# A change to a kernel

A Trainium2 kernel in raw Bass. Each change is traced through the code before it is run; then its result is given, and at the end why.

## The inputs

From the reference program:

~~~python
kernel_name = 'mk_flamingo_gated_d2_seqx_r4_a143e5'
~~~

The reference program's inputs, by name, type and shape:

~~~text
x: float32 [8, 256, 1024]
ctx_4096: float32 [8, 256, 1024]
g_xattn: float32 [2]
g_ffn: float32 [2]
L0_xattn_to_q_w: float32 [256, 256]
L0_xattn_to_q_b: float32 [256]
L0_xattn_to_k_w: float32 [256, 256]
L0_xattn_to_k_b: float32 [256]
L0_xattn_proj_k: float32 [1024, 128]
L0_xattn_merge_w: float32 [256, 256]
L0_xattn_merge_b: float32 [256]
L0_xattn_mlp_w1: float32 [512, 512]
L0_xattn_mlp_b1: float32 [512]
L0_xattn_bn_gamma: float32 [512]
L0_xattn_bn_beta: float32 [512]
L0_xattn_bn_mean: float32 [512]
L0_xattn_bn_var: float32 [512]
L0_xattn_mlp_w2: float32 [256, 512]
L0_xattn_mlp_b2: float32 [256]
L0_ffn_identity: float32 [1024, 1024]
L1_ffn_w_gate: float32 [512, 1024]
L1_ffn_s_wgate: float32 [512]
L1_ffn_w_up: float32 [512, 1024]
L1_ffn_s_wup: float32 [512]
L1_ffn_w_down: float32 [1024, 512]
L1_ffn_s_wdown: float32 [1024]
L1_ffn_inv_gate: float32 [1024]
L1_ffn_inv_up: float32 [1024]
L1_ffn_inv_inter: float32 [512]
~~~

## The kernel

This version passes the check below. Parts that the changes do not touch are left out, as marked.

~~~python
from contextlib import ExitStack
import concourse.bass as bass
from concourse import mybir
ALU = mybir.AluOpType
ACT = mybir.ActivationFunctionType
F32 = mybir.dt.float32
BF16 = mybir.dt.bfloat16
F16 = mybir.dt.float16
I32 = mybir.dt.int32
AX_X = mybir.AxisListType.X
AX_XY = mybir.AxisListType.XY
P = 128
BATCH, D, N = 8, 256, 1024
CH = D // P
HALF = 512
NT = N // P
HEADS, DH, LAND = 16, 16, 128
# ... lines 18 to 20 left out
BEATS = 16
# ... lines 22 to 31 left out
TILES = BATCH * D // P
# ... lines 33 to 37 left out
DK = P // HEADS1
KW = P + HEADS1
PRODUCTS = ((0, 0), (0, 1), (1, 0))
CHUNKS = ((0, 1, 2), (3, 4, 5), (6, 7))
def kept_tiles(nc, ctx):
    sb = lambda name, shape, dt=F32: ctx.enter_context(nc.sbuf_tensor(name, shape, dt))
    return {"IT": sb("IT", [P, 2, NT, N], F16), "WG": sb("WG", [P, 2, NT, INNER], F16), "WU": sb("WU", [P, 2, NT, INNER], F16),
# ... lines 45 to 51 stand in the diff
        def sem(name):
            return ctx.enter_context(nc.semaphore(name))
        q_dram = nc.dram_tensor("q_parts", (2, D, N), F16, kind="Internal").ap()
# ... lines 55 to 74 left out
        XW = sb("XW", [P, 2, CH, N], F16)
        XR = sb("XR", [P, 2, CH, N])
# ... lines 77 to 90 left out
        MU = sb("MU", [P, 2, HALF])
        SUMS = sb("SUMS", [P, HEADS * N // P])
        INV = sb("INV", [P, N])
# ... lines 94 to 99 stand in the diff
        WK = QKW[:, N // 2:N].rearrange("p (c d) -> p c d", c=CH)
        QS = IT
        CTXT = WG[:, 0].rearrange("p t i -> p (t i)").bitcast(F32).rearrange("p (c t k) -> p c t k", c=CH, t=NT)
        XP = WG[:, 1].rearrange("p t i -> p (t i)").rearrange("p (w c n) -> p w c n", w=2, c=CH)
        XIN = WD[:, 0].rearrange("p c n -> p (c n)").bitcast(F32).rearrange("p (c n) -> p c n", c=CH)
# ... lines 105 to 116 left out
        QF = XIN[:, 0, :].rearrange("p (a n) -> p a n", a=2)
        W1B = H[:, 0:CH, 0:HID]
        W1A = H[:, 0:CH, HID:N]
# ... lines 120 to 125 stand in the diff
        WQABS = XW[:, 1].rearrange("p c n -> p (c n)").bitcast(F32)[:, 0:D]
        def bank(name):
            return ctx.enter_context(nc.psum_tensor(name, [P, HALF], F32))
        ps = [bank(f"ps{i}") for i in range(2)]
        pm = [bank(f"pm{i}") for i in range(2)]
        pw = [bank(f"pw{i}") for i in range(2)]
        pv, pj = bank("pv"), bank("pj")
        eye_in = sem("eye_in"); proj_in = sem("proj_in"); wq_in = sem("wq_in"); wk_in = sem("wk_in"); qk_bias_in = sem("qk_bias_in"); w_loaded = sem("w_loaded"); vectors_in = sem("vectors_in"); k_bias = sem("k_bias"); setup_mm = sem("setup_mm")
        q_unit = sem("q_unit"); scales = sem("scales")
        x_in = sem("x_in"); ctx_in_s = sem("ctx_in_s"); xr_in = sem("xr_in")
        stats = sem("stats"); aggr = sem("aggr"); rstd = sem("rstd"); xn_done = sem("xn_done"); xn_high = sem("xn_high"); xn_low = sem("xn_low"); xw_done = sem("xw_done"); xw_high = sem("xw_high"); xw_low = sem("xw_low")
        ps_full = [sem(f"ps_full{i}") for i in range(2)]; ps_read = [sem(f"ps_read{i}") for i in range(2)]
        pm_full = [sem(f"pm_full{i}") for i in range(2)]; pm_read = [sem(f"pm_read{i}") for i in range(2)]
        pw_full = [sem(f"pw_full{i}") for i in range(2)]; pw_read = [sem(f"pw_read{i}") for i in range(2)]
        pv_full = sem("pv_full"); pv_read = sem("pv_read")
        pj_full = [sem(f"pj_full{i}") for i in range(2)]; pj_read = [sem(f"pj_read{i}") for i in range(2)]
        k_diag = sem("k_diag"); k_unit = sem("k_unit"); k_part = sem("k_part")
        msg_high = sem("msg_high"); msg_low = sem("msg_low"); h_high = sem("h_high"); h_low = sem("h_low")
# ... lines 144 to 146 left out
        nm_part = sem("nm_part"); nm_out = sem("nm_out"); nm_in = sem("nm_in")
        sums_in = sem("sums_in"); inverse = sem("inverse"); inv_out = sem("inv_out"); inv_in = sem("inv_in"); msg_scaled = sem("msg_scaled")
        mu_out = [sem(f"mu_out{i}") for i in range(2)]; msg_in = sem("msg_in")
        xr_ready = sem("xr_ready"); x1_out = sem("x1_out")
# ... lines 151 to 156 stand in the diff
        flat = lambda t: t.rearrange("p c n -> p (c n)")
        batch = lambda t, b: t[bass.ds(b, 1), :, :].rearrange("a (c p) n -> p (a c) n", p=P)
        COLUMN_SUMS, QUERY_BOUND, VALUE_BIAS, MERGED = 1, 2, 3, 4
# ... lines 160 to 169 left out
        STEPS = range(-2, BATCH + 2)
        AHEAD, CONSTS, SETUP = 4, 9, 0
# ... lines 172 to 177 stand in the diff
                uses += [(s + 2, *use) for use in (("source", 0), ("k", 0), ("q", 0), ("top", 0), ("q", 1), ("q", 2), ("q", 3))]
# ... lines 179 to 184 left out
            for use in uses:
                i = len(pj_place) % 2 if s < 0 else 0
                pj_place[use] = (i, filled[i])
# ... lines 188 to 197 stand in the diff
        lots = []
        for w, (src, dst) in enumerate(((ident_t, IT), (wg_t, WG), (wu_t, WU), (wd_t, WD))):
# ... lines 200 to 215 left out
        def _(sp):
# ... lines 217 to 301 left out
            def inverses(b):
                if here(b):
# ... lines 304 to 306 left out
                    sp.dma_start(inv_dram.rearrange("h (q c) -> (h q) c", c=HEADS * N // P), SUMS[:]).then_inc(inv_out, 16)
# ... lines 308 to 313 stand in the diff
            sp.dma_start(WK, rows(wk_t)).then_inc(wk_in, 16)
# ... lines 315 to 337 left out
        def _(pe):
            def mm(dst, l, r, first=True, last=True, **kw):
                return nc.tensor.matmul(dst, l, r, start=first, stop=last, **kw)
# ... lines 341 to 343 left out
            def column_sums():
# ... lines 345 to 348 left out
                last.then_inc(setup_mm, 1)
            def value_bias():
                pe.wait_ge(k_bias, CH)
# ... lines 352 to 358 stand in the diff
                    for c in range(CH):
                        last = mm(pw[g][:], WM[:, c, g * P:(g + 1) * P], W1B[:, c, :], c == 0, c == CH - 1)
                last.then_inc(setup_mm, 1)
# ... lines 362 to 549 left out
            for s in STEPS:
                for k in range(BEATS):
# ... lines 552 to 560 stand in the diff
                        setup_sums()
                    elif s == SETUP and k == 14:
# ... lines 563 to 566 left out
        def _(act):
# ... lines 568 to 570 left out
            def load_x(b):
                if here(b):
                    if b:
                        act.wait_ge(q_low, 4 * b)
                    act.dma_start(XIN, batch(x, b)).then_inc(x_in, 16)
            def load_xr(b):
# ... lines 577 to 582 stand in the diff
                    for half in range(2):
# ... lines 584 to 589 stand in the diff
                for dst, src in ((BK, bk), (BQ, bq)):
# ... lines 591 to 644 left out
            def relu(b, u):
                if here(b):
# ... lines 647 to 656 left out
                    nc.scalar.activation(H[:, o, half * HALF:(half + 1) * HALF], pw[i][:], ACT.Relu,
                                         bias=HBB[:, b, o:o + 1], scale=HSB[:, b, o:o + 1]).then_inc(pw_read[i], 1)
# ... lines 659 to 683 left out
            def beat(s, k):
# ... lines 685 to 697 left out
                if k in TURNS:
# ... lines 699 to 709 stand in the diff
            def bound_queries():
                dve.wait_ge(wq_in, 32)
                nc.vector.tensor_reduce(WQABS, WQ.rearrange("p c o -> p o c"), AX_X, ALU.add, apply_absolute_value=True).then_inc(q_unit, 1)
                nc.vector.tensor_reduce(QBOUND[:, 1:2], BQB, AX_X, ALU.max, apply_absolute_value=True).then_inc(q_unit, 1)
# ... lines 714 to 738 left out
            def value_bias():
                dve.wait_ge(setup_mm, VALUE_BIAS)
                nc.vector.tensor_copy(VBIAS[:], ps[0][:, 0:D]).then_inc(consts, 1)
            def fill_tiles():
                nc.vector.memset(VA[:].rearrange("p a h d -> p (a h d)"), 1.0).then_inc(consts, 1)
                nc.vector.memset(KE[:].rearrange("p a h e k -> p (a h e k)"), 0.0).then_inc(consts, 1)
# ... lines 745 to 752 stand in the diff
                nc.vector.tensor_reduce(TOPS[:, W2:W2 + 1], W2T.rearrange("p a b n -> p a (b n)"), AX_XY, ALU.max, apply_absolute_value=True).then_inc(w_set, 1)
                nc.vector.scalar_tensor_tensor(W1ABS[0], W1A, -1.0, W1A, ALU.mult, ALU.max).then_inc(w_set, 1)
                for g in range(CH):
                    nc.vector.tensor_copy(W1ABS[1][:, g, :], pw[g][:]).then_inc(w_set, 1)
# ... lines 757 to 760 left out
            def merged_constants():
# ... lines 762 to 788 left out
# ... lines 789 to 794 stand in the diff
                bank, done = projected("setup", "tops", 0)
                nc.vector.tensor_reduce(PTOP[:], bank[:].rearrange("p (i q) -> p i q", i=4), AX_X, ALU.max).then_inc(done, 1)
# ... lines 797 to 854 left out
            def norm_stats(b, c):
                if here(b):
                    if c == 0:
                        dve.wait_ge(x_in, 16 * (b + 1))
                    for k in range(2):
                        nc.vector.bn_stats(ST[:, c, k, :], XIN[:, c, k * HALF:(k + 1) * HALF]).then_inc(stats, 1)
            def norm_aggregate(b):
                if here(b):
                    for c in range(CH):
                        dve.wait_ge(stats, 4 * b + 2 * (c + 1))
                        nc.vector.memset(PACE[:, c:c + 1], 0.0)
                        nc.vector.bn_aggr(MV[:, b, c, :], ST[:, c, :, :].rearrange("p k s -> p (k s)")).then_inc(aggr, 1)
                    dve.wait_ge(aggr, (CH + 1) * b + CH)
                    nc.vector.tensor_scalar(VE[:, b], MV[:, b, :, 1], LN_EPS, X_SCALE ** -2.0, ALU.add, ALU.mult).then_inc(aggr, 1)
            def norm_apply(b):
                if here(b):
                    dve.wait_ge(rstd, b + 1)
                    for c in range(CH):
                        nc.vector.tensor_scalar(XIN[:, c, :], XIN[:, c, :], MV[:, b, c, 0:1], RSTD[:, b, c:c + 1], ALU.subtract, ALU.mult).then_inc(xn_done, 1)
# ... lines 874 to 1099 left out
            for s in STEPS:
                for k in range(BEATS):
                    if s == -2 and k == 1:
# ... lines 1103 to 1108 stand in the diff
                        merged_constants()
                    elif s == SETUP and k == 14:
# ... lines 1111 to 1121 left out
        def _(pool):
# ... lines 1123 to 1127 left out
            def fetch_again(i):
                if i < LOTS:
                    n = split_order[i]
                    if i == 0:
                        for use in (("source", 0), ("k", 0), ("q", 3)):
                            j, m = pj_place[(BATCH - 1, *use)]
                            pool.wait_ge(pj_read[j], m + 1)
# ... lines 1135 to 1140 stand in the diff
                    pool.dma_start(max_dram.rearrange("w p -> p w"), WMAX[:]).then_inc(max_out, 16)
                pool.wait_ge(max_out, 16)
                pool.dma_start(ALLMAX, max_dram.unsqueeze(0).to_broadcast([P, WEIGHTS, P])).then_inc(max_in, 16)
            def root(b):
                if here(b):
                    pool.wait_ge(aggr, (CH + 1) * (b + 1))
                    nc.gpsimd.tensor_tensor(RSTD[:, b], VE[:, b], MHALF[:, 0:CH], ALU.pow).then_inc(rstd, 1)
            def high_x(b, c):
                if here(b):
                    pool.wait_ge(xn_done, CH * b + c + 1)
# ... lines 1151 to 1164 left out
            pool.wait_ge(consts, 2)
            root(0)
            for c in range(CH):
                high_x(0, c)
# ... lines 1169 to 1175 stand in the diff
                    nc.gpsimd.tensor_copy(MH[:, half], MSG[:, :, half * HALF:(half + 1) * HALF]).then_inc(msg_high, 1)
# ... lines 1177 to 1209 left out
            for s in range(BATCH + 2):
                for k in range(BEATS):
                    if s == SETUP and k == 0:
# ... lines 1213 to 1223 stand in the diff
        def sem(name):
            return ctx.enter_context(nc.semaphore("t_" + name))
        SWG = sb("SWG", [P, INNER]); SWU = sb("SWU", [P, INNER]); SWD = sb("SWD", [P, N])
        IG = sb("IG", [P, N]); IU = sb("IU", [P, N]); II = sb("II", [P, INNER])
        BO = sb("BO", [P, P])
        GID = sb("GID", [P, 1])
        MHALF = sb("MHALF", [P, 1]); NMAGIC = sb("NMAGIC", [P, 1]); PMAGIC = sb("PMAGIC", [P, 1])
        XA = sb("XA", [P, 2, N])
# ... lines 1232 to 1240 stand in the diff
        XS = sb("XS", [P, 2, N]); QI = sb("QI", [P, 2, N], F16); QT = sb("QT", [P, 2, NT, P], F16)
        G = sb("G", [P, INNER]); U = sb("U", [P, INNER]); GU = sb("GU", [P, INNER]); EG = sb("EG", [P, INNER])
# ... lines 1243 to 1249 stand in the diff
            return [ctx.enter_context(nc.psum_tensor(f"t_{n}{i}", [P, HALF], F32)) for i in range(2)]
        pa, pb, pv, pw = pair("pa"), pair("pb"), pair("pv"), pair("pw")
        pa_full, pa_read = [[sem(f"pa_{k}{i}") for i in range(2)] for k in ("full", "read")]
        pb_full, pb_read = [[sem(f"pb_{k}{i}") for i in range(2)] for k in ("full", "read")]
        pv_full, pv_read = [[sem(f"pv_{k}{i}") for i in range(2)] for k in ("full", "read")]
# ... lines 1255 to 1265 stand in the diff
        eg_done = sem("eg_done"); gu_done = sem("gu_done"); silu = sem("silu"); inb = sem("inb"); xi_done = sem("xi_done")
        qin_done = sem("qin_done"); x4_done = sem("x4_done")
# ... lines 1268 to 1276 left out
        def fills():
            yield "pb", "x", 0, 2
# ... lines 1279 to 1285 stand in the diff
                    yield "pb", "gate", s - 1, 2
# ... lines 1287 to 1298 left out
        place, filled = {}, {"pa": 0, "pb": 0, "pv": 0, "pw": 0}
# ... lines 1300 to 1304 left out
        def _(sp):
            def load_x(t):
                if t >= 2:
                    for k in range(2):
# ... lines 1309 to 1331 stand in the diff
            for i in range(2):
                sp.wait_ge(out_dma[i], 16 * TILES // 2)
        @block.tensor
        def _(pe):
            def mm(dst, l, r, first=True, last=True, **kw):
                return nc.tensor.matmul(dst, l, r, start=first, stop=last, **kw)
            def take(read, banks, use, t, k=0):
                b, n = place[banks, use, t, k]
                if n:
                    pe.wait_ge(read[b], n)
                return b
            def wait_read(read, banks, use, t, ks):
                for k in ks:
                    b, n = place[banks, use, t, k]
                    pe.wait_ge(read[b], n + 1)
            def turn_over(dsts, reads, fulls, banks, use, t, src, n=NT):
                for k in range(n // 4):
                    b = take(reads, banks, use, t, k)
                    for j in range(4):
                        c = 4 * k + j
                        last = mm(dsts[b][:, j * P:(j + 1) * P], src[:, c * P:(c + 1) * P], EYE[:], is_transpose=True)
                    last.then_inc(fulls[b], 1)
            def turn_whole(dsts, reads, fulls, banks, use, t, src, n=NT):
                for k in range(n // 4):
                    b = take(reads, banks, use, t, k)
                    for j in range(4):
# ... lines 1358 to 1366 stand in the diff
            def identity(t, half):
                if half == 0:
                    pe.wait_ge(xt_high, 2 * (t + 1))
                    wait_read(pb_read, "pb", "x", t, (0, 1))
                b = take(pa_read, "pa", "a", t, half)
                for c in range(NT):
# ... lines 1373 to 1392 stand in the diff
                turn_over(pb, pb_read, pb_full, "pb", "t", t, WEIGHED)
# ... lines 1394 to 1407 left out
            def down(t):
                wait_read(pw_read, "pw", "qin", t, (0,))
                for half in range(2):
# ... lines 1411 to 1414 left out
                    last.then_inc(pw_full[b], 1)
            turn_x(0)
            for s in range(TILES + 2):
# ... lines 1418 to 1426 stand in the diff
                    turn_q(s - 1, GATE_OF)
# ... lines 1428 to 1441 left out
        def _(act):
            def copy_out(dst, src, full, read, banks, use, t, k=0):
                b, n = place[banks, use, t, k]
# ... lines 1445 to 1458 stand in the diff
                    for k in range(2):
                        b, n = place["pb", "x", t - 1, k]
                        act.wait_ge(pb_full[b], n + 1)
                nc.scalar.activation(XN[:], XA[:, t % 2, :], ACT.Identity, bias=NMR[:, XN_OF:XN_OF + 1], scale=RSTD[:, XN_OF:XN_OF + 1]).then_inc(xn_done, 1)
            def high_x(t):
# ... lines 1464 to 1466 left out
                for k in range(2):
# ... lines 1468 to 1479 stand in the diff
                    act.wait_ge(xs_done, 2 * t)
                nc.scalar.activation(XBF[:], XB[:, t % 2, :], ACT.Identity, bias=NMR[:, Q_OF:Q_OF + 1], scale=RSTD[:, Q_OF:Q_OF + 1]).then_inc(xbf_done, 1)
# ... lines 1482 to 1514 left out
            def gate_tanh(t):
                b, n = place["pw", "gate", t, 0]
                act.wait_ge(pw_read[b], n + 1)
                if t:
# ... lines 1519 to 1525 stand in the diff
                cur, prev, last = s < TILES, 1 <= s <= TILES, 2 <= s
                if prev:
# ... lines 1528 to 1535 stand in the diff
                    copy_inner(s - 2)
# ... lines 1537 to 1539 left out
                if cur:
                    exp_q(s)
# ... lines 1542 to 1548 stand in the diff
                if s + 1 < TILES:
                    high_x(s + 1)
        @block.gpsimd
        def _(pool):
# ... lines 1553 to 1573 left out
            for s in range(TILES + 2):
                cur, prev, last = s < TILES, 1 <= s <= TILES, 2 <= s
# ... lines 1576 to 1585 left out
        def _(dve):
# ... lines 1587 to 1596 left out
            def norm_shift(t, k):
                dve.wait_ge(rstd[k], t + 1)
                nc.vector.scalar_tensor_tensor(NMR[:, k:k + 1], MV[:, k, 0:1], -1.0, RSTD[:, k:k + 1], ALU.mult, ALU.mult).then_inc(nmr[k], 1)
            def stats_x(t):
                dve.wait_ge(x_in[t % 2], 16 * (t // 2 + 1))
# ... lines 1602 to 1624 stand in the diff
                nc.vector.tensor_scalar(SWU[:], SWU[:], UNIT[:, 2:3], 0.5, ALU.mult, ALU.mult).then_inc(units, 1)
                nc.vector.tensor_scalar(SWD[:], SWD[:], UNIT[:, 3:4], None, ALU.mult).then_inc(units, 1)
# ... lines 1627 to 1719 left out
            def add_e(t, half):
                if t:
                    dve.wait_ge(x4_done, t)
                c = slice(half * HALF, (half + 1) * HALF)
                b, n = place["pw", "down", t, half]
# ... lines 1725 to 1737 stand in the diff
                    add_b(s - 1)
# ... lines 1739 to 1742 left out
                    norm_shift(s - 1, Q_OF)
# ... lines 1744 to 1750 stand in the diff
                    scale_q(s - 1, UP_OF)
# ... lines 1752 to 1761 stand in the diff
# ... lines 1762 to 1779 left out
def kernel(**inputs):
    import numpy as np
    import concourse.bacc as bacc
# ... lines 1783 to 1789 stand in the diff
# ... lines 1790 to 1795 left out
        "w2_t": a["L0_xattn_mlp_w2"].T, "b2": a["L0_xattn_mlp_b2"],
        "ident_t": a["L0_ffn_identity"].T,
# ... lines 1798 to 1815 stand in the diff
~~~

## The check

Each version is built for the chip and then run in the instruction-level simulator with its race detector on. The run must end, and the outputs must be finite and agree with the reference within bounds. A version can fail by a data race, a semaphore race, a deadlock, NaN or inf, wrong values, a read of memory that it has not written, or a refusal by the build. The simulator fills memory that was never written with NaN and refuses most reads of bytes that still belong to an earlier tile. The race detector takes semaphore waits and drains, with what follows from them, as order. Queue order serves between TensorE's matmuls and transposes, except in the row-tile case below; on another engine it does not order a compute instruction's write after an earlier compute instruction's read, whatever the distance. It also counts as data races, when nothing orders them, two engines on one PSUM bank and 32-partition quadrant, reads included; two matmuls from different row tiles of one tiling mode into one bank and quadrant; and two Pool instructions in which different Q7 cores both read or both write the same 16 partitions, the cores being counted from each operand's start partition. A wait on an engine's compute instruction covers its earlier compute instructions. Most reads of SBUF or PSUM bytes last written under another tensor's name are refused, padding included.

## Change 1, to the kernel above

~~~diff
--- before.py
+++ after.py
@@ -45,7 +45,7 @@
             "WD": sb("WD", [P, 2, IC, N], F16), "UNIT": sb("UNIT", [P, WEIGHTS]), "GATE": sb("GATE", [P, 4]),
             "EYE": sb("EYE", [P, P]), "EYEH": sb("EYEH", [P, P], F16)}
 def attention_phase(nc, IT, WG, WU, WD, UNIT, GATE, EYE, EYEH, x, ctx_t, g_xattn, g_ffn, wq_t, bq, wk_t, bk, proj, wm_p, bm, w1a_t, w1b_t, b1,
-          bn_gamma, bn_beta, bn_mean, bn_var, w2_t, b2, eye, ident_t, wg_t, wu_t, wd_t, x1):
+          bn_gamma, bn_beta, bn_mean, bn_var, w2_t, b2, eye, ident_t, wg_t, wu_t, wd_t, ctx_in, blocks, kv_dram, x1):
     with ExitStack() as ctx:
         def sb(name, shape, dt=F32):
             return ctx.enter_context(nc.sbuf_tensor(name, shape, dt))
@@ -94,6 +94,7 @@
         MSG = sb("MSG", [P, CH, N]); H = sb("H", [P, HC, N]); HH = sb("HH", [P, HC, N], F16)
         ST = sb("ST", [P, CH, 2, 6]); MV = sb("MV", [P, BATCH, CH, 2]); VE = sb("VE", [P, BATCH, CH]); RSTD = sb("RSTD", [P, BATCH, CH])
         PACE = sb("PACE", [P, CH])
+        CMAX = sb("CMAX", [P, TILES]); CSUM = sb("CSUM", [P, TILES]); CINV = sb("CINV", [P, TILES])
         LOTMAX = sb("LOTMAX", [P, LOTS]); WMAX = sb("WMAX", [P, WEIGHTS])
         POW2 = sb("POW2", [P, WEIGHTS]); UP = sb("UP", [P, WEIGHTS])
         WQP = QKW[:, 0:N // 2].bitcast(F16).rearrange("p (t c d) -> p t c d", t=2, c=CH)
@@ -120,6 +121,12 @@
         WM = H[:, CH:HC, 0:D]
         WQ = H[:, CH:HC, D:2 * D]
         W2T = H[:, CH:HC, HID:N].rearrange("p a (b n) -> p a b n", b=2)
+        BO = SUMS[:]
+        CX = [XR[:, i // 2, i % 2, :] for i in range(4)]
+        CT = [MSG[:, i, :].rearrange("p (t c) -> p t c", t=NT) for i in range(2)]
+        CT += [HH[:, 2 * i:2 * i + 2, :].rearrange("p c n -> p (c n)").bitcast(F32).rearrange("p (t c) -> p t c", t=NT) for i in range(2)]
+        ET = [XW[:, i].rearrange("p c n -> p (c n)").bitcast(F32) for i in range(2)]
+        KV = [INV[:, P * i:P * (i + 1)] for i in range(8)]
         W1ABS = [MSG[:, :, i * HID:(i + 1) * HID] for i in range(2)]
         DIAGS = INV[:, 0:5 * P].rearrange("p (i q) -> p i q", i=5)
         BQB = XW[:, 0].rearrange("p c n -> p (c n)").bitcast(F32)[:, 0:D]
@@ -151,6 +158,7 @@
         lot_in = [sem(f"lot_in{i}") for i in range(2)]; again_in = [sem(f"again_in{i}") for i in range(2)]
         lot_max = sem("lot_max"); max_out = sem("max_out"); max_in = sem("max_in")
         w_scale = sem("w_scale"); w_high = sem("w_high"); w_low = sem("w_low")
+        c_in = [sem(f"c_in{i}") for i in range(2)]; c_max = sem("c_max"); c_exp = sem("c_exp"); c_inv = sem("c_inv"); kv_out = sem("kv_out")
         zeros = sem("zeros"); consts = sem("consts"); gates = sem("gates"); w_set = sem("w_set"); bn1 = sem("bn1"); bn2 = sem("bn2")
         rows = lambda t: t.rearrange("(c p) n -> p c n", p=P)
         cols = lambda t: t.rearrange("(c p) -> p c", p=P)
@@ -172,6 +180,10 @@
         TURNS = (BEATS - AHEAD, BEATS - AHEAD + 1)
         here = lambda b: 0 <= b < BATCH
         pj_place, pw_place, filled = {}, {}, [0, 0]
+        KV_FILLS, KV_BEAT = (2 * TILES, TILES), 6
+        def tile_at(s, k, first):
+            t, odd = divmod(BEATS * (s + 2) + k - KV_BEAT - first, 2)
+            return t if not odd and 0 <= t < TILES else None
         for s in STEPS:
             uses = []
             if here(s + 2):
@@ -188,10 +200,10 @@
                 filled[i] += 1
             if here(s - 2):
                 for u in range(2 * CH):
-                    pw_place[s - 2, 2, u] = (len(pw_place) % 2, len(pw_place) // 2)
+                    pw_place[s - 2, 2, u] = (len(pw_place) % 2, KV_FILLS[len(pw_place) % 2] + len(pw_place) // 2)
             if here(s - 1):
                 for u in range(2 * HC):
-                    pw_place[s - 1, 1, u] = (len(pw_place) % 2, len(pw_place) // 2)
+                    pw_place[s - 1, 1, u] = (len(pw_place) % 2, KV_FILLS[len(pw_place) % 2] + len(pw_place) // 2)
         def maxima_at(s, k):
             m = k + AHEAD
             return (s + 1, m) if m < BEATS else (s + 2, m - BEATS)
@@ -308,6 +320,7 @@
                     sp.wait_ge(inv_out, 16 * (b + 1))
                     sp.dma_start(INV[:], inv_dram.unsqueeze(0).to_broadcast([P // HEADS, HEADS, N])).then_inc(inv_in, 16)
             sp.dma_start(EYE[:], eye).then_inc(eye_in, 16)
+            sp.dma_start(BO, blocks).then_inc(eye_in, 16)
             sp.dma_start(PROJ[:], rows(proj)).then_inc(proj_in, 16)
             sp.dma_start(WQ, rows(wq_t)).then_inc(wq_in, 16)
             sp.dma_start(BQB, bq.unsqueeze(0).to_broadcast([P, D])).then_inc(wq_in, 16)
@@ -352,7 +365,24 @@
                 for g in range(CH):
                     last = mm(ps[0][:, g * P:(g + 1) * P], KBIAS[:, g, :], EYE[:], is_transpose=True)
                 last.then_inc(setup_mm, 1)
+            def turn_exponentials(t, half):
+                pe.wait_ge(c_exp, t + 1)
+                if 2 * t + half:
+                    pe.wait_ge(pw_read[0], 2 * t + half)
+                for j in range(4):
+                    c = 4 * half + j
+                    last = mm(pw[0][:, j * P:(j + 1) * P], CX[t % 4][:, c * P:(c + 1) * P], EYE[:], is_transpose=True)
+                last.then_inc(pw_full[0], 1)
+            def keys_values(t):
+                pe.wait_ge(pw_read[0], 2 * t + 2)
+                if t:
+                    pe.wait_ge(pw_read[1], t)
+                for c in range(NT):
+                    last = mm(pw[1][:, 0:P], ET[t % 2][:, c * P:(c + 1) * P], CT[t % 4][:, c, :], c == 0, c == NT - 1)
+                last.then_inc(pw_full[1], 1)
             def merged_products():
+                for i in range(2):
+                    pe.wait_ge(pw_read[i], KV_FILLS[i])
                 pe.wait_ge(w_loaded, 16 * len(WEIGHTS_IN))
                 pe.wait_ge(vectors_in, 16 * len(VECTORS))
                 for g in range(CH):
@@ -552,9 +582,14 @@
                     if s == -2 and k == 2:
                         query_bound()
                     elif s == -2 and k == 3:
-                        pe.wait_ge(eye_in, 16)
+                        pe.wait_ge(eye_in, 32)
                         value_bias()
                     beat(s, k)
+                    for half in range(2):
+                        if tile_at(s, k, half) is not None:
+                            turn_exponentials(tile_at(s, k, half), half)
+                    if tile_at(s, k, 2) is not None:
+                        keys_values(tile_at(s, k, 2))
                     if s == SETUP and k == 7:
                         merged_products()
                     elif s == SETUP and k == 10:
@@ -577,6 +612,8 @@
                 if here(b):
                     if b >= 2:
                         act.wait_ge(x1_out, 16 * CH * (b - 1))
+                    else:
+                        act.wait_ge(pw_full[0], KV_FILLS[0])
                     act.dma_start(XR[:, b % 2], batch(x, b)).then_inc(xr_in, 16)
             def store(b, c):
                 if here(b):
@@ -584,6 +621,25 @@
                         i, n = pw_place[b, 2, 2 * c + half]
                         act.wait_ge(pw_read[i], n + 1)
                     act.dma_start(batch(x1, b)[:, c, :], XR[:, b % 2, c, :]).then_inc(x1_out, 16)
+            tile = lambda v, i: v.rearrange("b d n -> (b d) n")[P * i:P * (i + 1), :]
+            def load_tile(t):
+                if t < TILES:
+                    if t >= 4:
+                        act.wait_ge(pw_full[0], 2 * (t - 3))
+                        act.wait_ge(pw_full[1], t - 3)
+                    act.dma_start(CX[t % 4], tile(ctx_in, t)).then_inc(c_in[t % 2], 16)
+                    act.dma_start(CT[t % 4], ctx_t[t // CH, :, t % CH]).then_inc(c_in[t % 2], 16)
+            def exponential_tile(t):
+                act.wait_ge(c_max, t + 1)
+                nc.scalar.activation(CX[t % 4], CX[t % 4], ACT.Exp, bias=CMAX[:, t:t + 1], accum_out=CSUM[:, t:t + 1]).then_inc(c_exp, 1)
+            def turned_exponentials(t, half):
+                if t == 0 and half == 0:
+                    act.wait_ge(setup_mm, QUERY_BOUND)
+                    act.wait_ge(q_unit, 2)
+                elif t >= 2 and half == 0:
+                    act.wait_ge(pw_full[1], t - 1)
+                act.wait_ge(pw_full[0], 2 * t + half + 1)
+                nc.scalar.activation(ET[t % 2][:, half * HALF:(half + 1) * HALF], pw[0][:], ACT.Copy).then_inc(pw_read[0], 1)
             load_ctx(0)
             load_x(0)
             with nc.allow_non_contiguous_dma(reason="small vectors of parameters, once"):
@@ -699,11 +755,19 @@
                     turned_maxima(s + 1, k - TURNS[0])
                 if split_at(s, k) is not None:
                     high_part(split_at(s, k))
+            for t in range(2):
+                load_tile(t)
             act.wait_ge(vectors_in, 16 * len(VECTORS))
             nc.scalar.activation(GATE[:], GRAW[:], ACT.Tanh).then_inc(gates, 1)
             for s in STEPS:
                 for k in range(BEATS):
                     beat(s, k)
+                    for half in range(2):
+                        if tile_at(s, k, half) is not None:
+                            turned_exponentials(tile_at(s, k, half), half)
+                    if tile_at(s, k, -1) is not None:
+                        exponential_tile(tile_at(s, k, -1))
+                        load_tile(tile_at(s, k, -1) + 2)
             act.wait_ge(x1_out, 16 * CH * BATCH)
         @block.vector
         def _(dve):
@@ -745,8 +809,21 @@
                 dve.wait_ge(consts, 6)
                 nc.vector.memset(KE[ROWS // 2:ROWS, :, :, 0, :].rearrange("p a h k -> p (a h) k"), 2.0 ** MAX_SHIFT).then_inc(consts, 1)
                 nc.vector.memset(KE[P - ROWS // 2:P, :, :, 1, :].rearrange("p a h k -> p (a h) k"), 2.0 ** MAX_SHIFT).then_inc(consts, 1)
-                dve.wait_ge(eye_in, 16)
+                dve.wait_ge(eye_in, 32)
                 nc.vector.tensor_copy(EYEH[:], EYE[:]).then_inc(consts, 1)
+            def tile_maximum(t):
+                dve.wait_ge(c_in[t % 2], 32 * (t // 2 + 1))
+                nc.vector.tensor_reduce(CMAX[:, t:t + 1], CX[t % 4], AX_X, ALU.max, negate=True).then_inc(c_max, 1)
+            def keys_values(t):
+                dve.wait_ge(c_exp, t + 1)
+                nc.vector.reciprocal(CINV[:, t:t + 1], CSUM[:, t:t + 1]).then_inc(c_inv, 1)
+                dve.wait_ge(c_inv, t + 1)
+                if t >= 8:
+                    dve.wait_ge(kv_out, 16 * (t // 4 - 1))
+                elif t == 0:
+                    dve.wait_ge(eye_in, 32)
+                dve.wait_ge(pw_full[1], t + 1)
+                nc.vector.scalar_tensor_tensor(KV[t % 8], pw[1][:, 0:P], CINV[:, t:t + 1], BO, ALU.mult, ALU.mult).then_inc(pw_read[1], 1)
             def setup_magnitudes():
                 dve.wait_ge(setup_mm, MERGED)
                 nc.vector.tensor_reduce(TOPS[:, W1:W1 + 1], W1A, AX_XY, ALU.max, apply_absolute_value=True).then_inc(w_set, 1)
@@ -789,6 +866,7 @@
                 nc.vector.tensor_reduce(TOPS[:, 3:4], ROWSUM[:, 0], AX_X, ALU.max).then_inc(bn2, 1)
                 dve.wait_ge(bn2, 13)
                 dve.wait_ge(w_set, 7)
+                dve.wait_ge(kv_out, 16 * (TILES // 4))
                 for i in range(5):
                     nc.vector.tensor_scalar(DIAGS[:, i], EYE[:], TOPS[:, i:i + 1], None, ALU.mult).then_inc(w_set, 1)
             def layer_tops():
@@ -1103,6 +1181,10 @@
                         value_bias()
                         fill_tiles()
                     beat(s, k)
+                    if tile_at(s, k, 3) is not None:
+                        keys_values(tile_at(s, k, 3))
+                    if tile_at(s, k, -2) is not None:
+                        tile_maximum(tile_at(s, k, -2))
                     if s == SETUP and k == 8:
                         setup_magnitudes()
                     elif s == SETUP and k == 11:
@@ -1135,6 +1217,10 @@
                     elif i >= 2:
                         pool.wait_ge(w_low, i - 1)
                     pool.dma_start(lot_view(STAGES[i % 2], n), lots[n][1]).then_inc(again_in[i % 2], 16)
+            def store_keys_values(i):
+                pool.wait_ge(pw_read[1], 4 * (i + 1))
+                pool.dma_start(kv_dram[4 * i:4 * i + 4].rearrange("t p k -> p t k"),
+                               INV[:, 4 * P * (i % 2):4 * P * (i % 2 + 1)].rearrange("p (t k) -> p t k", t=4)).then_inc(kv_out, 16)
             def share_maxima():
                 pool.wait_ge(lot_max, LOTS + WEIGHTS)
                 with nc.allow_non_contiguous_dma(reason="a column of maxima for each weight, once"):
@@ -1169,7 +1255,9 @@
             root(1)
             for c in range(CH):
                 high_x(1, c)
+            store_keys_values(0)
             root(2)
+            store_keys_values(1)
             def high_messages(b, half):
                 if here(b):
                     pool.wait_ge(msg_scaled, 2 * b + half + 1)
@@ -1213,11 +1301,13 @@
                         for n in range(2):
                             fetch(n)
                     beat(s, k)
+                    if s == SETUP and k in (2, 8):
+                        store_keys_values(2 + k // 8)
                     if s == SETUP and k == 11:
                         pool.wait_ge(bn1, 1)
                         nc.gpsimd.tensor_tensor(HPOW[:], HSCALE[:], MHALF[:, 0:HC], ALU.pow).then_inc(bn1, 1)
                         pool.wait_ge(bn2, 6)
-def tile_phase(nc, IT, WG, WU, WD, UNIT, GATE, EYE, EYEH, x1, ctx_t, ctx_in, sw_gate, sw_up, sw_down, inv_gate, inv_up, inv_inter, blocks, out):
+def tile_phase(nc, IT, WG, WU, WD, UNIT, GATE, EYE, EYEH, x1, kv_dram, sw_gate, sw_up, sw_down, inv_gate, inv_up, inv_inter, blocks, out):
     with ExitStack() as ctx:
         def sb(name, shape, dt=F32):
             return ctx.enter_context(nc.sbuf_tensor("t_" + name, shape, dt))
@@ -1232,9 +1322,7 @@
         XB = sb("XB", [P, 2, N])
         OUT = sb("OUT", [P, 2, N])
         XN = sb("XN", [P, N]); XT = sb("XT", [P, 2, NT, P], F16)
-        CX = sb("CX", [P, N]); ECX = sb("ECX", [P, N])
-        CT = sb("CT", [P, NT, P]); ET = sb("ET", [P, NT, P])
-        KV = sb("KV", [P, KW])
+        KV = sb("KV", [P, 2, KW])
         EQ = sb("EQ", [P, N])
         RQ = sb("RQ", [P, NT, HEADS1]); WEIGHED = sb("WEIGHED", [P, N])
         XBF = sb("XBF", [P, N], BF16)
@@ -1243,7 +1331,7 @@
         INB = sb("INB", [P, INNER], BF16); XI = sb("XI", [P, INNER]); QIN = sb("QIN", [P, INNER], F16); QTI = sb("QTI", [P, IC, P], F16)
         YD = sb("YD", [P, N])
         ST = sb("ST", [P, 3, 2, 6]); MV = sb("MV", [P, 3, 2]); VE = sb("VE", [P, 3]); PACE = sb("PACE", [P, 3]); RSTD = sb("RSTD", [P, 3])
-        NMR = sb("NMR", [P, 3]); CMAX = sb("CMAX", [P, 1]); CSUM = sb("CSUM", [P, 1]); CINV = sb("CINV", [P, 1])
+        NMR = sb("NMR", [P, 3])
         AM = sb("AM", [P, 3])
         SC = sb("SC", [P, 3, 3]); RSC = sb("RSC", [P, 3])
         def pair(n):
@@ -1255,11 +1343,10 @@
         pw_full, pw_read = [[sem(f"pw_{k}{i}") for i in range(2)] for k in ("full", "read")]
         small_in = sem("small_in"); wide_in = sem("wide_in")
         consts = sem("consts"); mhalf = sem("mhalf"); units = sem("units"); xt_high = sem("xt_high")
-        x_in = [sem(f"x_in{i}") for i in range(2)]; c_in = sem("c_in"); ct_in = sem("ct_in"); out_dma = [sem(f"out_dma{i}") for i in range(2)]
+        x_in = [sem(f"x_in{i}") for i in range(2)]; kv_in = [sem(f"kv_in{i}") for i in range(2)]; out_dma = [sem(f"out_dma{i}") for i in range(2)]
         stats = [sem(f"stats{i}") for i in range(3)]; aggr = [sem(f"aggr{i}") for i in range(3)]
         veps = [sem(f"veps{i}") for i in range(3)]; rstd = [sem(f"rstd{i}") for i in range(3)]; nmr = [sem(f"nmr{i}") for i in range(3)]
-        xn_done = sem("xn_done"); cmax_done = sem("cmax_done"); ecx_done = sem("ecx_done")
-        cinv_done = sem("cinv_done"); eq_done = sem("eq_done"); rq_done = sem("rq_done")
+        xn_done = sem("xn_done"); eq_done = sem("eq_done"); rq_done = sem("rq_done")
         xbf_done = sem("xbf_done"); xs_done = sem("xs_done"); am_done = sem("am_done")
         sc_done = sem("sc_done"); rsc_done = sem("rsc_done"); rounded = sem("rounded"); qi_done = sem("qi_done")
         am_inner = sem("am_inner"); sc_inner = sem("sc_inner"); rsc_inner = sem("rsc_inner"); rnd_inner = sem("rnd_inner")
@@ -1279,7 +1366,7 @@
             for s in range(TILES + 2):
                 cur, prev, last = s < TILES, 1 <= s <= TILES, 2 <= s
                 if cur:
-                    yield from (("pa", "a", s, 2), ("pb", "e", s, 2), ("pv", "kv", s, 1))
+                    yield "pa", "a", s, 2
                 if last:
                     yield "pw", "qin", s - 2, 1
                 if prev:
@@ -1309,23 +1396,21 @@
                         b, n = place["pb", "t", t - 2, k]
                         sp.wait_ge(pb_read[b], n + 1)
                 sp.dma_start(XA[:, t % 2, :], tile(x1, t)).then_inc(x_in[t % 2], 16)
-            def load_c(t):
-                if t:
-                    sp.wait_ge(ecx_done, t)
-                sp.dma_start(CX[:], tile(ctx_in, t)).then_inc(c_in, 16)
-                if t:
-                    b, n = place["pv", "kv", t - 1, 0]
-                    sp.wait_ge(pv_full[b], n + 1)
-                sp.dma_start(CT[:], ctx_t[t // CH, :, t % CH]).then_inc(ct_in, 16)
+            def load_kv(t):
+                if t >= 2:
+                    for k in range(3):
+                        b, n = place["pv", "b", t - 2, k]
+                        sp.wait_ge(pv_full[b], n + 1)
+                sp.dma_start(KV[:, t % 2, 0:P], kv_dram[t]).then_inc(kv_in[t % 2], 16)
             load_x(0)
-            load_c(0)
+            load_kv(0)
             sp.dma_start(BO[:], blocks).then_inc(small_in, 16)
             for dst, src in WIDE:
                 sp.dma_start(dst, src).then_inc(wide_in, 16)
             for s in range(TILES + 2):
                 if s + 1 < TILES:
                     load_x(s + 1)
-                    load_c(s + 1)
+                    load_kv(s + 1)
                 if s >= 2:
                     sp.wait_ge(x4_done, s - 1)
                     sp.dma_start(tile(out, s - 2), OUT[:, s % 2, :]).then_inc(out_dma[s % 2], 16)
@@ -1358,9 +1443,6 @@
                         c = 4 * k + j
                         last = mm(dsts[b][:, j * P:(j + 1) * P], src[:, c * P:(c + 1) * P], EYEH[:])
                     last.then_inc(fulls[b], 1)
-            def turn_e(t):
-                pe.wait_ge(ecx_done, t + 1)
-                turn_over(pb, pb_read, pb_full, "pb", "e", t, ECX)
             def turn_x(t):
                 pe.wait_ge(xn_done, t + 1)
                 turn_over(pb, pb_read, pb_full, "pb", "x", t, XN)
@@ -1373,20 +1455,15 @@
                     for k, (x, w) in enumerate(((0, 0), (0, 1), (1, 0))):
                         last = mm(pa[b][:], XT[:, x, c, :], IT[:, w, c, half * HALF:(half + 1) * HALF], c == k == 0, c == NT - 1 and k == 2)
                 last.then_inc(pa_full[b], 1)
-            def keys_values(t):
-                pe.wait_ge(ct_in, 16 * (t + 1))
-                wait_read(pb_read, "pb", "e", t, (0, 1))
-                b = take(pv_read, "pv", "kv", t)
-                for c in range(NT):
-                    last = mm(pv[b][:, 0:P], ET[:, c, :], CT[:, c, :], c == 0, c == NT - 1)
-                last.then_inc(pv_full[b], 1)
             def linear_attention(t):
                 pe.wait_ge(eq_done, t + 1)
-                wait_read(pv_read, "pv", "kv", t, (0,))
+                pe.wait_ge(kv_in[t % 2], 16 * (t // 2 + 1))
+                if t == 0:
+                    pe.wait_ge(consts, 4)
                 for k, chunks in enumerate(CHUNKS):
                     b = take(pv_read, "pv", "b", t, k)
                     for j, c in enumerate(chunks):
-                        last = mm(pv[b][:, j * KW:(j + 1) * KW], EQ[:, c * P:(c + 1) * P], KV[:])
+                        last = mm(pv[b][:, j * KW:(j + 1) * KW], EQ[:, c * P:(c + 1) * P], KV[:, t % 2, :])
                     last.then_inc(pv_full[b], 1)
             def turn_back(t):
                 wait_read(pv_read, "pv", "b", t, (0, 1, 2))
@@ -1418,9 +1495,7 @@
                 cur, prev, last = s < TILES, 1 <= s <= TILES, 2 <= s
                 if cur:
                     identity(s, 0)
-                    turn_e(s)
                     identity(s, 1)
-                    keys_values(s)
                 if last:
                     turn_inner(s - 2)
                 if prev:
@@ -1445,14 +1520,6 @@
                 act.wait_ge(full[b], n + 1)
                 nc.scalar.activation(dst, src[b][:], ACT.Copy).then_inc(read[b], 1)
             four = lambda x, k: x[:, 4 * k:4 * k + 4, :].rearrange("p t c -> p (t c)")
-            def exp_c(t):
-                act.wait_ge(cmax_done, t + 1)
-                if t:
-                    act.wait_ge(cinv_done, t)
-                    for k in range(2):
-                        b, n = place["pb", "e", t - 1, k]
-                        act.wait_ge(pb_full[b], n + 1)
-                nc.scalar.activation(ECX[:], CX[:], ACT.Exp, bias=CMAX[:], accum_out=CSUM[:]).then_inc(ecx_done, 1)
             def normed(t):
                 act.wait_ge(nmr[XN_OF], t + 1)
                 if t:
@@ -1468,12 +1535,6 @@
                     b, n = place["pb", "x", t, k]
                     act.wait_ge(pb_full[b], n + 1)
                     nc.scalar.activation(four(XT[:, 0], k), pb[b][:], ACT.Copy, scale=X_SCALE).then_inc(xt_high, 1)
-            def copy_e(t):
-                if t:
-                    b, n = place["pv", "kv", t - 1, 0]
-                    act.wait_ge(pv_full[b], n + 1)
-                for k in range(2):
-                    copy_out(four(ET, k), pb, pb_full, pb_read, "pb", "e", t, k)
             def normed_bf16(t):
                 act.wait_ge(nmr[Q_OF], t + 1)
                 if t:
@@ -1519,7 +1580,6 @@
                     act.wait_ge(silu, t)
                 nc.scalar.activation(EG[:], G[:], ACT.Tanh, scale=0.5).then_inc(eg_done, 1)
             act.wait_ge(consts, 2)
-            exp_c(0)
             normed(0)
             high_x(0)
             for s in range(TILES + 2):
@@ -1528,8 +1588,6 @@
                     normed_bf16(s - 1)
                 if last:
                     quantized_inner(s - 2)
-                if cur:
-                    copy_e(s)
                 if prev:
                     quantized(s - 1, GATE_OF)
                 if last:
@@ -1542,7 +1600,6 @@
                 if prev:
                     copy_q(s - 1, UP_OF)
                 if s + 1 < TILES:
-                    exp_c(s + 1)
                     normed(s + 1)
                 if prev:
                     gate_tanh(s - 1)
@@ -1602,23 +1659,6 @@
                 if t:
                     dve.wait_ge(xn_done, t)
                 norm_stats(t, XN_OF, XA[:, t % 2, :])
-            def max_c(t):
-                dve.wait_ge(c_in, 16 * (t + 1))
-                if t:
-                    dve.wait_ge(ecx_done, t)
-                nc.vector.tensor_reduce(CMAX[:], CX[:], AX_X, ALU.max, negate=True).then_inc(cmax_done, 1)
-            def invert_c(t):
-                dve.wait_ge(ecx_done, t + 1)
-                nc.vector.reciprocal(CINV[:], CSUM[:]).then_inc(cinv_done, 1)
-            def keys_values(t):
-                dve.wait_ge(cinv_done, t + 1)
-                b, n = place["pv", "kv", t, 0]
-                dve.wait_ge(pv_full[b], n + 1)
-                if t:
-                    for k in range(3):
-                        bb, m = place["pv", "b", t - 1, k]
-                        dve.wait_ge(pv_full[bb], m + 1)
-                nc.vector.scalar_tensor_tensor(KV[:, 0:P], pv[b][:, 0:P], CINV[:], BO[:], ALU.mult, ALU.mult).then_inc(pv_read[b], 1)
             def unit_constants():
                 dve.wait_ge(wide_in, 96)
                 nc.vector.tensor_scalar(SWG[:], SWG[:], UNIT[:, 1:2], None, ALU.mult).then_inc(units, 1)
@@ -1725,13 +1765,13 @@
                 dve.wait_ge(pw_full[b], n + 1)
                 nc.vector.scalar_tensor_tensor(YD[:, c], pw[b][:], SC[:, t % 3, 2:3], SWD[:, c], ALU.mult, ALU.mult).then_inc(pw_read[b], 1)
             stats_x(0)
-            max_c(0)
             norm_shift(0, XN_OF)
             low_x(0)
             nc.vector.scalar_tensor_tensor(GID[:], UNIT[:, 0:1], 1.0 / X_SCALE, GATE[:, 2:3], ALU.mult, ALU.mult).then_inc(units, 1)
             dve.wait_ge(units, 1)
             dve.wait_ge(small_in, 16)
-            nc.vector.tensor_copy(KV[:, P:KW], BO[:, ::DK]).then_inc(consts, 1)
+            for i in range(2):
+                nc.vector.tensor_copy(KV[:, i, P:KW], BO[:, ::DK]).then_inc(consts, 1)
             for s in range(TILES + 2):
                 cur, prev, last = s < TILES, 1 <= s <= TILES, 2 <= s
                 if prev:
@@ -1744,7 +1784,6 @@
                 if last:
                     scale_inner(s - 2)
                 if cur:
-                    invert_c(s)
                     add_a(s, 0)
                 if prev:
                     scale_q(s - 1, GATE_OF)
@@ -1752,10 +1791,7 @@
                 if cur:
                     add_a(s, 1)
                     stats_a(s)
-                    keys_values(s)
                     norm_shift(s, A_OF)
-                if s + 1 < TILES:
-                    max_c(s + 1)
                 if last:
                     add_e(s - 2, 0)
                 if s + 1 < TILES:
@@ -1783,7 +1819,8 @@
     from concourse.bass_utils import run_bass_kernel_spmd
     a = {k: np.asarray(v) for k, v in inputs.items()}
     shared = {"g_xattn": a["g_xattn"], "g_ffn": a["g_ffn"], "eye": np.eye(P, dtype=np.float32),
-              "ctx_t": a["ctx_4096"].reshape(BATCH, CH, P, NT, P).transpose(0, 4, 1, 3, 2)}
+              "ctx_t": a["ctx_4096"].reshape(BATCH, CH, P, NT, P).transpose(0, 4, 1, 3, 2),
+              "ctx_in": a["ctx_4096"], "blocks": np.kron(np.eye(P // 32), np.ones((32, 32))).astype(np.float32)}
     attention = {
         "x": a["x"],
         "wq_t": a["L0_xattn_to_q_w"].T, "bq": a["L0_xattn_to_q_b"],
@@ -1798,18 +1835,17 @@
         "wg_t": a["L1_ffn_w_gate"].T, "wu_t": a["L1_ffn_w_up"].T, "wd_t": a["L1_ffn_w_down"].T,
     }
     tiles = {
-        "ctx_in": a["ctx_4096"],
         "sw_gate": a["L1_ffn_s_wgate"], "sw_up": a["L1_ffn_s_wup"], "sw_down": a["L1_ffn_s_wdown"],
         "inv_gate": a["L1_ffn_inv_gate"], "inv_up": a["L1_ffn_inv_up"], "inv_inter": a["L1_ffn_inv_inter"],
-        "blocks": np.kron(np.eye(P // 32), np.ones((32, 32))).astype(np.float32),
     }
     nc = bacc.Bacc("TRN2", target_bir_lowering=False, num_devices=1)
     arrays = {f"in_{k}": np.ascontiguousarray(v) for k, v in (shared | attention | tiles).items()}
     aps = {k[3:]: nc.dram_tensor(k, v.shape, mybir.dt.from_np(v.dtype), kind="ExternalInput").ap() for k, v in arrays.items()}
     out = nc.dram_tensor("out", (BATCH, D, N), F32, kind="ExternalOutput").ap()
+    kv_dram = nc.dram_tensor("keys_values", (TILES, P, P), F32, kind="Internal").ap()
     x1 = nc.dram_tensor("x1", (BATCH, D, N), F32, kind="Internal").ap()
     with ExitStack() as ctx:
         kept = kept_tiles(nc, ctx)
-        attention_phase(nc, **kept, **{n: aps[n] for n in ("ctx_t", "g_xattn", "g_ffn", "eye", *attention)}, x1=x1)
-        tile_phase(nc, **kept, **{n: aps[n] for n in ("ctx_t", *tiles)}, x1=x1, out=out)
+        attention_phase(nc, **kept, **{n: aps[n] for n in ("ctx_t", "g_xattn", "g_ffn", "eye", "ctx_in", "blocks", *attention)}, kv_dram=kv_dram, x1=x1)
+        tile_phase(nc, **kept, **{n: aps[n] for n in ("blocks", *tiles)}, kv_dram=kv_dram, x1=x1, out=out)
     return run_bass_kernel_spmd(nc, [arrays], core_ids=[0]).results[0]["out"]
~~~

### Trace

1. Hunks in order.
- `attention_phase` gains `ctx_in`, `blocks` and `kv_dram`.
- New SBUF tiles `CMAX`, `CSUM`, `CINV` are [128, 16] F32.
- New views: `BO` on `SUMS`, `CX` on `XR`, `CT` on `MSG` and `HH`, `ET` on `XW`, `KV` on `INV`.
- New semaphores: `c_in[2]`, `c_max`, `c_exp`, `c_inv`, `kv_out`.
- `KV_FILLS` = (32, 16) and `tile_at` are added, and `pw_place` is shifted by the fills.
- SP loads `blocks` on `eye_in`, and the printed waits rise from 16 to 32.
- PE, ACT, DVE and Pool gain a keys-and-values pipeline.
- `load_xr` gains a wait, and the diagonals gain a wait on `kv_out`.
- The tile phase loses the same computation and gets `KV[P, 2, KW]`, `load_kv`, `kv_in` and a wait of `consts` at 4.
- The host arguments move.

2. Beats. With index g = 16(s+2)+k, tile t has its maximum at g=4+2t, exponential at 5+2t, transposes at 6+2t and 7+2t, PE product at 8+2t and DVE evacuation at 9+2t. Tile 0 runs at 4, 5, 6, 7, 8, 9. Tile 7 has its product at 22. Tile 15 has its transposes at 36 and 37, its product at 38 (s=0, k=6) and its evacuation at 39 (k=7). `merged_products` comes after that at k=7 on PE, and `setup_magnitudes` at k=8 on DVE.

3. Shapes. `TILES` = 8·256/128 = 16. `SUMS` is [128, 128], as `BO` needs. `ET` is 2·1024 F16 viewed as 1024 F32. Two `HH` rows give 1024 F32. `KV` takes 8·128 = 1024 columns of `INV`. `ctx_t[b, :, ch]` is [128, 8, 128], matching `CT`. All views stay under their own tensor's name. The transposes write F32 within one 2 KiB bank. Attention grows by 192 B per partition plus padding, and the tile phase shrinks.

4. Can the loads race on `c_in`? Each tile adds 32, and DVE waits `32 * (t // 2 + 1)`. Tile 2 is issued after ACT passed `c_max` ≥ 1, which follows DVE's wait of 32 on `c_in[0]`. The same holds for tile 14 after tile 12. The Trainium skill's DMA page warns of two DMAs in flight on one semaphore. Here both belong to one full count of 32, so no wait can be met by a mixture.

5. Slot reuse of `CX` and `CT`. `load_tile(4)` waits `pw_full[0]` ≥ 2 and `pw_full[1]` ≥ 1, which means tile 0 has been transposed and multiplied. `load_tile(15)` waits 24 and 12, which is tile 11. ACT issues tile 4 at g=9, and PE's product of tile 0 at g=8 needs only ACT's copies from g=6 and 7. No cycle appears.

6. Slot reuse of `ET`. ACT's tile 2 waits `pw_full[1]` ≥ 1, so product 0 has finished. PE's product of t waits `pw_read[0]` ≥ 2t+2: 2 for t=0, 16 for t=7, 32 for t=15. At g=8 PE first issues the half-0 transpose of tile 1, which needs `pw_read[0]` ≥ 2, already supplied by tile 0. The first write of `ET` waits `QUERY_BOUND` and `q_unit` ≥ 2, covering the readers of `WQABS` and `BQB`.

7. `pw` counts. After the pipeline `pw_read` stands at 32 and 16, which `merged_products` waits for. The placed fills start at 32 and 16, so the printed `n + 1` uses agree. ACT's relu increments of `pw_read[1]` need a later PE fill, which itself comes after 16, so Pool's waits at 4, 8, 12 and 16 count only DVE's evacuations.

8. Can `kv_out` be met by mixed increments? Evacuation 8 at g=25 waits 16 and evacuation 12 at g=33 waits 32. Store 1 is issued after `root(2)`, which needs the aggregate of batch 2. `load_x(2)` waits `q_low` ≥ 8, the last low q parts of batch 1, since `QF` lies in `XIN`. That points to an aggregate late in s=-1, behind g=25 on DVE, which would keep store 1 out of wait 16. Its exact beat is left out.

9. Store 2 is issued after Pool's `beat(0, 2)` and needs `pw_read[1]` ≥ 12. If Pool got there before DVE's wait at (0, 1), both stores could supply the count of 32. Whatever holds Pool in its first beats of s=0 is left out. Store 3 needs 16 evacuations and so follows wait 32. The wait of 64 counts everything. This remains a residual risk, not a shown fault.

10. Deadlock through Pool? Store 0 needs evacuation 3 at g=15; evacuation 8 needs only store 0. Evacuation 12 needs store 1, thus `aggr` 9, which the placement in s=-1 would supply. Store 3 comes at k=8, before the diagonals late in setup. No printed line closes a cycle.

11. Aliases at the end of the pipeline. `load_xr(0)` waits `pw_full[0]` ≥ 32. It would hang only if ACT reached it before its own copies at s=0, k=4 and k=5. Its call is left out, but `x1_out` for batch b-2, stored in step b, places such loads late in a step. `W1ABS` overwrites `MSG` after DVE waited `pw_full[1]` ≥ 16. The diagonals overwrite `INV` after `kv_out` ≥ 64. `BO` is last read at (0, 7), while the sums of batch 0 belong to the end of its attention; the transfer line is left out.

12. `eye_in`: both printed waiters use 32. `BO` is covered for DVE by `fill_tiles` and again at t=0.

13. Tile phase, `KV`. `load_kv(2)` waits the three `pv_full` fills of tile 0. PE waits `kv_in[t % 2]` at 16, 16, 32 and so on, to 128 for tile 15. The ones columns are two DVE copies behind `consts` 4. That total needs two other increments, in agreement with ACT's wait of 2. DVE's copies come after `norm_shift(0, XN_OF)`, which needs Pool's `rstd`. `kv_dram` landed before DVE passed 64 in phase one.

14. Removed waits. DVE's old `keys_values(s)` waited for the linear products of s-1, which also ordered `norm_shift(s, A_OF)` after `exp_q(s-1)` read `NMR`. Does that order survive? `add_b(s - 1)` opens step s and consumes the transposes of `WEIGHED`, which depend on those products and thus on `eq_done`. `EQ` reuse follows by `nmr`. The `fills` order drops only the removed uses, and the PE loop drops the same ones.

15. Forecast: the printed counts and aliases close. The riskiest new access is the reuse of a `KV` slot at t=8, closed by `dve.wait_ge(kv_out, 16 * (t // 4 - 1))`, with the single `kv_out` semaphore as the main remaining doubt. A pass is expected.

Verdict before the run: it passes the check (chance of passing: 74 in 100).

### Result

The version failed with a semaphore race.

~~~text
SemaphoreRace: DVE (I-6638) waits for semaphore $186 kv_out >= 32, which can be met by Pool (I-8171) (incremented it to 32) and also by Pool (I-8180) (incremented it to 48): on hardware the wait may pass after either.
~~~

## Trying a fix

Step 9 found it: the wait of `keys_values(12)` for 32 counts store 1, yet store 2, which raises `kv_out` to 48, needs only `pw_read[1]` at 12. Nothing orders store 2 after store 1's completion. The waits of tiles 13 to 15 are likewise exposed, so the fix makes each store await its predecessor.

~~~diff
--- before.py
+++ after.py
@@ -1220,4 +1220,6 @@
             def store_keys_values(i):
                 pool.wait_ge(pw_read[1], 4 * (i + 1))
+                if i:
+                    pool.wait_ge(kv_out, 16 * i)
                 pool.dma_start(kv_dram[4 * i:4 * i + 4].rearrange("t p k -> p t k"),
                                INV[:, 4 * P * (i % 2):4 * P * (i % 2 + 1)].rearrange("p (t k) -> p t k", t=4)).then_inc(kv_out, 16)
~~~

Store i is now issued only after the earlier stores have supplied 16 * i, so its increment follows every increment counted by a DVE wait of 16 or 32. The new waits on 16, 32 and 48 need only stores already issued, whose own sources are complete, so they close no cycle. No memory or count changes. The remaining risk is another fault hidden behind this one, in aliases or waits whose lines are left out. Chance of passing: 82 in 100.

The patched version stopped with an error in the simulator.

~~~text
RuntimeError: Attempt to wait on semaphore #192 t_x4_done but uncleared and last updated by bn2
~~~

### A second try, on top of the first

The first fault is gone: the build passes to the simulator and the `kv_out` message no longer appears. Another now shows: `t_x4_done` sits on #192, the number of `bn2`. The change added six semaphores to attention, and a net three over both phases. With `kv_out` at #186, the printed order puts `bn2` at #192, so #193 to #255 of the 256 leave 63. The tile phase's printed list has 64, `x4_done` last, so it likely receives the first freed number, still holding the old count. A repair must save one semaphore. `kv_in` needs no pair if SP awaits load t-1 before issuing load t: every increment that PE's wait for tile t does not count then follows those that it counts. All its uses are printed.

~~~diff
--- before.py
+++ after.py
@@ -1346,5 +1346,5 @@
         small_in = sem("small_in"); wide_in = sem("wide_in")
         consts = sem("consts"); mhalf = sem("mhalf"); units = sem("units"); xt_high = sem("xt_high")
-        x_in = [sem(f"x_in{i}") for i in range(2)]; kv_in = [sem(f"kv_in{i}") for i in range(2)]; out_dma = [sem(f"out_dma{i}") for i in range(2)]
+        x_in = [sem(f"x_in{i}") for i in range(2)]; kv_in = sem("kv_in"); out_dma = [sem(f"out_dma{i}") for i in range(2)]
         stats = [sem(f"stats{i}") for i in range(3)]; aggr = [sem(f"aggr{i}") for i in range(3)]
         veps = [sem(f"veps{i}") for i in range(3)]; rstd = [sem(f"rstd{i}") for i in range(3)]; nmr = [sem(f"nmr{i}") for i in range(3)]
@@ -1404,5 +1404,7 @@
                         b, n = place["pv", "b", t - 2, k]
                         sp.wait_ge(pv_full[b], n + 1)
-                sp.dma_start(KV[:, t % 2, 0:P], kv_dram[t]).then_inc(kv_in[t % 2], 16)
+                if t:
+                    sp.wait_ge(kv_in, 16 * t)
+                sp.dma_start(KV[:, t % 2, 0:P], kv_dram[t]).then_inc(kv_in, 16)
             load_x(0)
             load_kv(0)
@@ -1460,5 +1462,5 @@
             def linear_attention(t):
                 pe.wait_ge(eq_done, t + 1)
-                pe.wait_ge(kv_in[t % 2], 16 * (t // 2 + 1))
+                pe.wait_ge(kv_in, 16 * (t + 1))
                 if t == 0:
                     pe.wait_ge(consts, 4)
~~~

The tile phase's printed list falls to 63 semaphores, so `x4_done` should take #255 and no freed number is used. Load t waits only for load t-1, issued earlier by the same queue, so no cycle arises; PE's waits run from 16 to 256 and both slots remain. The risk is a semaphore declared in left-out lines, which would still land on a freed number, or a later fault in the tile phase. Chance of passing: 84 in 100.

The patched version passed the check.

The run confirms that the semaphore numbers now fit and that both waits hold in the check; it was not run on a chip. Both patches cure their faults. Successive stores no longer overlap, and neither do successive loads; Pool's commands after a store's new wait and SP's commands after a load's new wait are held back too. The count of 64 assumed that left-out lines declare no semaphore. "Load t waits only for load t-1" is false: from t=2, `load_kv` also waits for three `pv_full` fills. "A repair must save one semaphore" is too strong: the message objects to a number that is uncleared, so clearing it between the phases would be another repair. The first try's "its increment follows every increment counted by a DVE wait of 16 or 32" holds only for a store that the wait does not count: the wait of 32 counts store 1 itself.

## Why change 1 failed

The deciding rule is the message's, and the Trainium skill's DMA page supports it: the 16 engines finish independently, so a later DMA's increments can fill an earlier one's count. On a chip (not run) 16 + 15 + 1 makes 32 with one engine of store 1 unfinished, and tile 12 may overwrite slot 4 while it is being read. Before the change there was no store to wait for: the product went from PSUM into the tile phase's `KV`, behind `pv_full` waits.

The second rule is the simulator's: a semaphore number taken over from a closed phase with a count left on it must be cleared before it is waited on. A count left on it could meet a new wait early. The Trainium skill's overview page gives 256 semaphores per NeuronCore, and both phases together had stayed within the fresh numbers before the change.

The trace in hindsight. Step 9 found the exact pair and then left it: "This remains a residual risk, not a shown fault." It left open whether anything held Pool back in its first beats of s=0, and had only positions to set side by side (DVE's wait at (0, 1), Pool after `beat(0, 2)`). A beat number gives program order on one engine and no order between two.

The printed gate shows the gap: a gate on `pw_read[1]` that by itself followed DVE's wait would need at least the 13th evacuation, as step 9 correctly saw for store 3, which needs 16.

Step 8 answered the same question for the wait of 16 by a dependency through DVE's aggregate; step 9 found none for the wait of 32 and still did not count it as a fault. Step 15 then named the access at t=8 as the riskiest, although the wait for 32 was the one with a named unresolved partner. Its sentence "the printed counts and aliases close" is false for that count of 32.

Step 1 listed the new semaphores and step 3 added up bytes, but no step counted semaphores over both phases. The second patch saves one.

To carry over. When several DMAs in flight share one counting semaphore, check for each intermediate wait that each DMA it does not count has a gate, its own or an earlier wait on its issuing engine, that can be met only after that wait has passed, or after the increments that it counts; matching beat numbers on two engines do not give that order. Count the semaphores a change adds over all phases, as well as the bytes.
